# A change to a kernel

A Trainium2 kernel in raw Bass. Each change is traced through the code before it is run; then its result is given, and at the end why.

## The inputs

The reference program's inputs, by name, type and shape:

~~~text
x: float32 [8, 256, 1024]
itok_B_0_23: int32 [8]
L0_cond_W: float32 [1024, 1024]
L0_cond_b: float32 [1024]
L0_cond_lora_As: float32 [32, 1024, 16]
L0_cond_lora_Bs: float32 [32, 16, 1024]
L0_ffn_gate_Wq: int32 [2752, 512]
L0_ffn_up_Wq: int32 [2752, 512]
L0_ffn_down_Wq: int32 [1024, 1376]
L0_ffn_gate_scale: float32 [2752, 16]
L0_ffn_gate_zero: float32 [2752, 16]
L0_ffn_up_scale: float32 [2752, 16]
L0_ffn_up_zero: float32 [2752, 16]
L0_ffn_down_scale: float32 [1024, 43]
L0_ffn_down_zero: float32 [1024, 43]
~~~

## The kernel

This version passes the check below. Lines that stand in the diff are not repeated here, as marked.

~~~python
from contextlib import ExitStack
import concourse.bass as bass
from concourse import mybir
F32 = mybir.dt.float32
F32R = mybir.dt.float32r
I32 = mybir.dt.int32
ALU = mybir.AluOpType
ACT = mybir.ActivationFunctionType
ds = bass.ds
P = 128
D = 1024
KT = D // P
MB = KT // 2
NT = 512
BT = 256
R = 16
HALVES = 2
TN = 2
HT = TN * NT
INTER = 2752
PAIRS = INTER // (2 * P)
NPAIR = PAIRS + 1
TAIL = INTER - PAIRS * 2 * P
LASTM = TAIL - P
TAILJ = TAIL // 2
GROUPS = 16
LORA_SCALE = 2.0
SLOTS = 32
X_CHUNKS = 4
UNITS = TN * KT
GU = NPAIR * 4
UP = GU - TN
DN = TN * KT
DH = NPAIR * DN
SP_PAIR = 6
STEPS = 4 + PAIRS * SP_PAIR + 2
CR = 4
def build(nc, xT, idx, wT, bias, loraA, loraB, guq, gusz, dq, dsz, out):
    ctx = ExitStack()
    with ctx:
        def sb(name, shape, dt):
            return ctx.enter_context(nc.sbuf_tensor(name, shape, dt))
        def pb(name, shape):
            return ctx.enter_context(nc.psum_tensor(name, shape, F32))
        def sem(name):
            return ctx.enter_context(nc.semaphore(name))
        Ch = sb("Ch", [P, KT, HT], F32R)
        Cl = sb("Cl", [P, KT, HT], F32R)
        acc = sb("acc", [P, KT, HT], F32)
        Wh = sb("Wh", [P, 2, 2 * D], F32R)
        Wl = sb("Wl", [P, 2, 2 * D], F32R)
        Hh = sb("Hh", [P, 2 * TN * HT], F32R)
        Hl = sb("Hl", [P, 2 * TN * HT], F32R)
        raw = sb("raw", [P, 2, D], I32)
        sz = sb("sz", [P, 2, 2, 2, P], F32)
        rawd = sb("rawd", [P, D], I32)
        szd = sb("szd", [P, 2, D], F32)
        tmp = sb("tmp", [P, 2, D], F32)
        sg = sb("sg", [P, 2, NT], F32)
# ... lines 60 to 80 stand in the diff
        w_high = sem("w_high")
        lh_high = sem("lh_high")
        c_high = sem("c_high")
# ... lines 84 to 89 stand in the diff
        b_split = sem("b_split")
        w_split = sem("w_split")
        lh_split = sem("lh_split")
        c_split = sem("c_split")
        gu_split = sem("gu_split")
        wd_split = sem("wd_split")
        h_split = sem("h_split")
        unpacked = sem("unpacked")
        centered = sem("centered")
        scaled = sem("scaled")
        silu_done = sem("silu_done")
        hf_done = sem("hf_done")
        added = sem("added")
        lora_mm = sem("lora_mm")
        c_mm = sem("c_mm")
        g_mm = sem("g_mm")
        u_mm = sem("u_mm")
        d_mm = sem("d_mm")
# ... lines 108 to 115 stand in the diff
            return t[:, TN * HT + tile * D:TN * HT + (tile + 1) * D]
        def h_part(t, tile, n, p0=0, p1=P):
            return t[p0:p1, tile * HT + n * NT:tile * HT + (n + 1) * NT]
        def step(j, i):
            return 4 + j * SP_PAIR + i
        @block.sync
        def _(sp):
            sp.dma_start(bcol[:, :], bias).then_inc(bias_in, 16)
            def load_gate_up(half, T, slot):
                sp.dma_start(raw[:, slot, :], guq[ds(T, 1), :, :].rearrange("t p n -> (t p) n"))\
                    .then_inc(gu_in[slot], 16)
                sp.dma_start(sz[:, slot, :, :, :].rearrange("p z g n -> p (z g n)"),
                             gusz[ds(T, 1), :, :].rearrange("t g n -> (t g) n").unsqueeze(1)
                             .broadcast_to([GROUPS, P // GROUPS, 4 * P])).then_inc(gu_in[slot], 16)
            def load_down(T):
                sp.dma_start(rawd[:, :], dq[ds(T, 1), :, :].rearrange("t p n -> (t p) n")).then_inc(d_in, 16)
                sp.dma_start(szd[:, :, :].rearrange("p z n -> p (z n)"),
# ... lines 133 to 177 stand in the diff
                sp.wait_ge(b_split, half * TN + TN)
                load_down(0)
                sp.wait_ge(stored, half * 64 + 16)
                for n in range(TN):
                    sp.dma_start(acc[:, :, n * NT:(n + 1) * NT],
                                 xT[ds(half * TN + n, 1), :, :].rearrange("t p (k c) -> (t p) k c", k=KT))\
                        .then_inc(acc_in[n], 16)
                with sp.Fori(0, PAIRS) as j:
                    for t in range(2):
                        sp.wait_ge(scaled, half * STEPS + j * SP_PAIR + 2 * t + 2 + CR)
                        load_gate_up(half, j * 2 + 2 + t, t)
                    sp.wait_ge(scaled, half * STEPS + step(j, 2) + CR)
                    load_down(j + 1)
                sp.wait_ge(scaled, half * STEPS + step(PAIRS, 1) + CR)
# ... lines 192 to 259 stand in the diff
                    round_q(step(j, 0), wd_part(Hh, 0), tmp[:, 0, :])
                    sigmoid(j, 0)
                    round_q(step(j, 1), wd_part(Hh, 1), tmp[:, 1, :])
                    round_h(j, 0)
                    sigmoid(j, 1)
                    round_h(j, 1)
                    act.wait_ge(u_mm, half * UP + j * 4 + 2)
                    round_gate_up(step(j, 2), 0)
                    sigmoid(j, 2)
                    round_h(j, 2)
                    sigmoid(j, 3)
                    round_h(j, 3)
                    act.wait_ge(u_mm, half * UP + j * 4 + 4)
                    round_gate_up(step(j, 4), 1)
                j = PAIRS
                act.wait_ge(d_mm, half * DH + j * DN + CR)
                round_q(step(j, 0), wd_part(Hh, 0), tmp[:, 0, :])
                sigmoid(j, 0)
                round_h(j, 0)
                round_q(step(j, 1), wd_part(Hh, 1), tmp[:, 1, :])
# ... lines 280 to 297 stand in the diff
            dve.sem_inc(wd_split, CR)
# ... lines 299 to 306 stand in the diff
                    for i, (p0, p1, packed, high) in enumerate(parts):
                        dst = tmp[p0:p1, q, :].bitcast(I32)
                        if high:
                            ins = dve.tensor_scalar(dst, packed, 4, 15, ALU.arith_shift_right, ALU.bitwise_and)
                        else:
                            ins = dve.tensor_scalar(dst, packed, 15, None, ALU.bitwise_and)
                        if i == len(parts) - 1:
                            ins.then_inc(unpacked, 1)
                    dve.wait_ge(unpacked, half * STEPS + v + 1)
                    dve.tensor_tensor(shape(tmp[:, q, :]), shape(tmp[:, q, :].bitcast(I32)), zeros, ALU.subtract)\
                       .then_inc(centered, 1)
                    dve.wait_ge(centered, half * STEPS + v + 1)
                    dve.tensor_tensor(shape(tmp[:, q, :]), shape(tmp[:, q, :]), scales, ALU.mult).then_inc(scaled, 1)
                def dequantise_gate_up(v, slot, nib, landed, tmp_read):
                    if nib == 0:
                        dve.wait_ge(gu_in[slot], landed)
                    zs = [sz[:, slot, i, :, :].unsqueeze(2).broadcast_to([P, 2, MB, P]) for i in range(2)]
# ... lines 324 to 378 stand in the diff
                    s = u % 2
                    dve.wait_ge(sig_done, half * GU + j * 4 + u + 1)
                    dve.tensor_tensor(sg[:, s, :], pg[:, s, 0, :], sg[:, s, :], ALU.mult).then_inc(silu_done, 1)
                    dve.wait_ge(u_mm, half * UP + j * 4 + u + 1)
                    dve.wait_ge(silu_done, half * GU + j * 4 + u + 1)
                    dve.tensor_tensor(hf[:, s, :], pg[:, s, 1, :], sg[:, s, :], ALU.mult).then_inc(hf_done, 1)
                def low_h(j, u):
                    dve.wait_ge(h_high, half * GU + j * 4 + u + 1)
                    low(h_part(Hl, u // 2, u % 2), hf[:, u % 2, :], f(h_part(Hh, u // 2, u % 2)), h_split)
                def add(j, n, m):
                    i = n * KT + m
                    if m == 0:
                        dve.wait_ge(acc_in[n], (half + 1) * 16)
                    dve.wait_ge(d_mm, half * DH + j * DN + i + 1 + CR)
                    a = acc[:, m, n * NT:(n + 1) * NT]
                    dve.tensor_tensor(a, a, pd[:, i % 4, :], ALU.add).then_inc(added, 1)
# ... lines 395 to 403 stand in the diff
                    low_h(j, 0)
                    landed = (half * NPAIR + j + 2) * 32
                    dequantise_gate_up(step(j, 2), 0, 0, landed, (wd_split, half * 2 * NPAIR + 2 * j + 1 + CR))
                    dequantise_gate_up(step(j, 3), 0, 1, landed, (wd_split, half * 2 * NPAIR + 2 * j + 2 + CR))
                    make_h(j, 1)
# ... lines 409 to 416 stand in the diff
                    low_h(j, 3)
                    for n in range(TN):
                        for m in range(KT):
                            add(j, n, m)
                            if n == 0 and m < 2:
                                low_gate_up(step(j, 4 + m), 1, m)
# ... lines 423 to 435 stand in the diff
                dve.wait_ge(scaled, half * STEPS + STEPS + CR)
                dve.memset(szd[:, :, :], 0.0).then_inc(szd_zero, 1)
                for n in range(TN):
                    i = half * GU + j * 4 + 2 + n + 1
                    dve.wait_ge(sig_done, i)
                    dve.tensor_tensor(sg[0:LASTM, n, :], pg[0:LASTM, n, 0, :], sg[0:LASTM, n, :], ALU.mult)\
                       .then_inc(silu_done, 1)
                    dve.wait_ge(silu_done, i)
                    dve.wait_ge(u_copied, half * TN + n + 1)
                    dve.tensor_tensor(hf[0:LASTM, n, :], hf[0:LASTM, n, :], sg[0:LASTM, n, :], ALU.mult)\
                       .then_inc(hf_done, 1)
                    dve.wait_ge(h_high, i)
                    low(h_part(Hh, 1, n, LASTM, P), hf[0:LASTM, n, :], f(h_part(Hh, 1, n, 0, LASTM)), h_split)
                for n in range(TN):
                    for m in range(KT):
                        add(j, n, m)
# ... lines 452 to 500 stand in the diff
                        pe.matmul(o, wh, Cl[:, k, cs], start=False, stop=False)
                        last = pe.matmul(o, wl, Ch[:, k, cs], start=False, stop=(k == KT - 1))
                    return last
                def gate_up_unit(j, t, n):
                    u = t * TN + n
                    pe.wait_ge(h_split, half * GU + j * 4 + u - 1 + CR)
                    if t == 0:
                        pe.wait_ge(c_split, half * UNITS + (n + 1) * KT)
                    project(j, t, n, 0).then_inc(g_mm, 1)
                    project(j, t, n, 1).then_inc(u_mm, 1)
                def down(j, terms):
                    for n in range(TN):
                        pe.wait_ge(h_split, half * GU + j * 4 + 3 + n + CR)
                        if n == 0:
                            pe.wait_ge(wd_split, half * 2 * NPAIR + j * 2 + 2 + CR)
                        for m in range(KT):
                            i = n * KT + m
                            pe.wait_ge(added, half * DH + j * DN + i - 3 + CR)
                            for a, (w, h, tile) in enumerate(terms):
                                lo = TN * HT + tile * D + m * P
                                last = pe.matmul(pd[:, i % 4, :], w[:, lo:lo + P], h_part(h, tile, n),
                                                 start=(a == 0), stop=(a == len(terms) - 1))
                            last.then_inc(d_mm, 1)
                with pe.Fori(0, PAIRS) as j:
                    for t in range(2):
                        for n in range(TN):
                            gate_up_unit(j, t, n)
                    down(j, [(w, h, t) for t in range(2) for w, h in ((Hh, Hh), (Hh, Hl), (Hl, Hh))])
                j = PAIRS
                for n in range(TN):
                    gate_up_unit(j, 0, n)
                for n in range(TN):
                    pe.wait_ge(h_split, half * GU + j * 4 + 2 + n - 1 + CR)
                    project(j, 1, n, 0).then_inc(g_mm, 1)
                down(j, [(Hh, Hh, 0), (Hh, Hl, 0), (Hl, Hh, 0), (Hh, Hh, 1), (Hl, Hh, 1)])
def kernel(x, itok_B_0_23, L0_cond_W, L0_cond_b, L0_cond_lora_As, L0_cond_lora_Bs,
           L0_ffn_gate_Wq, L0_ffn_up_Wq, L0_ffn_down_Wq, L0_ffn_gate_scale, L0_ffn_gate_zero,
           L0_ffn_up_scale, L0_ffn_up_zero, L0_ffn_down_scale, L0_ffn_down_zero):
    import numpy as np
    import concourse.bacc as bacc
    from concourse.bass_utils import run_bass_kernel_spmd
    def c_rows(a):
        a = a.reshape(*a.shape[:-1], GROUPS, MB, 8, 2)
        lead = tuple(range(a.ndim - 4))
        return a.transpose(*lead, *(len(lead) + i for i in (3, 1, 0, 2)))
    def inter_tiles(a):
        main = a[:PAIRS * 2 * P].reshape(PAIRS, P, 2, -1).transpose(0, 2, 1, 3).reshape(2 * PAIRS, P, -1)
        tail = a[PAIRS * 2 * P:].reshape(TAILJ, 2, -1)
        return [*main, np.concatenate([tail[:, 0], tail[:P - TAILJ, 1]]), tail[P - TAILJ:, 1]]
    def gate_up(g, u):
        g, u = inter_tiles(g), inter_tiles(u)
        last = np.concatenate([g[-1], u[-1]])
        return np.stack([np.stack([a, b]) for a, b in zip(g[:-1], u[:-1])] + [np.stack([last, last])])
    x = np.asarray(x)
    xT = x.reshape(HALVES * TN, NT, KT, P).transpose(0, 3, 2, 1).reshape(HALVES * TN, P, KT * NT)
    W = np.asarray(L0_cond_W)
    wT = c_rows(W.T).reshape(KT, P, 2 * MB, P).transpose(2, 1, 0, 3).reshape(KT, P, D)
    bias = c_rows(np.asarray(L0_cond_b)).reshape(KT, P).T
    loraA = np.asarray(L0_cond_lora_As).reshape(SLOTS, KT, P, R).transpose(0, 2, 1, 3).reshape(SLOTS, P, KT * R)
    loraB = c_rows(np.asarray(L0_cond_lora_Bs)).reshape(SLOTS, R, D)
    guq = gate_up(np.asarray(L0_ffn_gate_Wq), np.asarray(L0_ffn_up_Wq))
    guq = guq.reshape(-1, 2, P, GROUPS, MB, 8).transpose(0, 3, 5, 1, 4, 2).reshape(-1, P, D)
    gz = gate_up(np.asarray(L0_ffn_gate_zero), np.asarray(L0_ffn_up_zero))
    gs = gate_up(np.asarray(L0_ffn_gate_scale), np.asarray(L0_ffn_up_scale))
    gusz = np.stack([gz, gs], axis=1).transpose(0, 4, 1, 2, 3).reshape(-1, GROUPS, 4 * P)
    dqT = np.asarray(L0_ffn_down_Wq).T
    tail = dqT[PAIRS * P:]
    dq = np.concatenate([dqT[:PAIRS * P].reshape(PAIRS, P, D),
                         np.concatenate([tail, tail[:P - TAILJ]])[None],
                         np.concatenate([tail[P - TAILJ:], tail[P - TAILJ:]])[None]])
    z, s = np.asarray(L0_ffn_down_zero).T, np.asarray(L0_ffn_down_scale).T
    zs = np.stack([z, s], axis=1).reshape(-1, 2 * D)
    t = 4 * PAIRS
    dsz = np.concatenate([zs[:t].reshape(PAIRS, 4, 2 * D), np.stack([zs[t], zs[t + 1], zs[t + 2], zs[t]])[None],
                          np.stack([zs[t + 1], zs[t + 2], zs[t + 1], zs[t + 2]])[None]])
    nc = bacc.Bacc("TRN2", target_bir_lowering=False, num_devices=1)
    arrays = {"xT": xT, "idx": np.asarray(itok_B_0_23).reshape(1, -1), "wT": wT, "bias": bias, "loraA": loraA,
              "loraB": loraB, "guq": guq, "gusz": gusz, "dq": dq, "dsz": dsz}
    arrays = {n: np.ascontiguousarray(a) for n, a in arrays.items()}
    args = [nc.dram_tensor(n, a.shape, mybir.dt.from_np(a.dtype), kind="ExternalInput").ap()
            for n, a in arrays.items()]
    out = nc.dram_tensor("outT", xT.shape, F32, kind="ExternalOutput").ap()
    build(nc, *args, out)
    r = run_bass_kernel_spmd(nc, [arrays], core_ids=[0])
    y = r.results[0]["outT"].reshape(HALVES * TN, P, KT, NT)
    return y.transpose(0, 3, 2, 1).reshape(x.shape)
~~~

## The check

Each version is built for the chip and then run in the instruction-level simulator with its race detector on. The run must end, and the outputs must be finite and agree with the reference within bounds. A version can fail by a data race, a semaphore race, a deadlock, NaN or inf, wrong values, a read of memory that it has not written, or a refusal by the build. The simulator fills memory that was never written with NaN and refuses most reads of bytes that still belong to an earlier tile.

## Change 1, to the kernel above

~~~diff
--- before.py
+++ after.py
@@ -60,21 +60,21 @@
         hf = sb("hf", [P, 2, NT], F32)
         lh = sb("lh", [P, NT], F32R)
         araw = sb("araw", [P, 2, KT * R], F32)
-        Ah = sb("Ah", [P, 2, KT * R], F32R)
-        Al = sb("Al", [P, 2, KT * R], F32R)
+        A = sb("A", [P, 2 * KT, 3 * R], F32R)
         bcol = sb("bcol", [P, KT], F32)
         pg = pb("pg", [P, 2, 2, NT])
         pd = pb("pd", [P, 4, NT])
-        x_in = [sem(f"x_in{q}") for q in range(2)]
+        x_in = [sem(f"x_in{c}") for c in range(X_CHUNKS)]
         w_in = [sem(f"w_in{q}") for q in range(2)]
         gu_in = [sem(f"gu_in{q}") for q in range(2)]
         d_in = sem("d_in")
-        lora_in = sem("lora_in")
+        a_in = sem("a_in")
+        b_in = sem("b_in")
         acc_in = [sem(f"acc_in{n}") for n in range(TN)]
         bias_in = sem("bias_in")
         stored = sem("stored")
         szd_zero = sem("szd_zero")
-        lh_zero = sem("lh_zero")
+        lora_zero = sem("lora_zero")
         x_high = sem("x_high")
         a_high = sem("a_high")
         b_high = sem("b_high")
@@ -84,6 +84,7 @@
         q_high = sem("q_high")
         h_high = sem("h_high")
         sig_done = sem("sig_done")
+        set_loaded = sem("set_loaded")
         u_copied = sem("u_copied")
         x_split = sem("x_split")
         a_split = sem("a_split")
@@ -108,8 +109,12 @@
         block = ctx.enter_context(nc.Block())
         def f(ap):
             return ap.bitcast(F32)
-        def x_part(t, c):
-            return t[:, c * 2 * NT:(c + 1) * 2 * NT]
+        x_raw = [tmp[:, 0, :], tmp[:, 1, :], sg[:, :, :].rearrange("p s n -> p (s n)"),
+                 hf[:, :, :].rearrange("p s n -> p (s n)")]
+        def x_part(n, c):
+            if n == 0 and c == 0:
+                return Wl[:, 0, D:2 * D], Wl[:, 1, D:2 * D]
+            return tuple(t[:, c * 2 * NT:(c + 1) * 2 * NT] for t in (Hh, Hl))
         def gu_part(t, slot, v):
             return t[:, slot, :].rearrange("p (g v n) -> p g v n", g=2, v=2)[:, :, v, :]
         def wd_part(t, tile):
@@ -133,45 +138,55 @@
                              dsz[ds(T, 1), :, :].rearrange("t g n -> (t g) n").unsqueeze(1)
                              .broadcast_to([4, P // 4, 2 * D])).then_inc(d_in, 16)
             with sp.Fori(0, HALVES) as half:
-                for n in range(TN):
-                    nt = half * TN + n
-                    adapters = [sp.value_load(idx[0:1, ds(nt * 2 + b, 1)], min_val=0, max_val=SLOTS - 1)
-                                for b in range(2)]
-                    def load_x(c):
-                        if c >= 2 or n > 0:
-                            sp.wait_ge(x_split, half * 2 * X_CHUNKS + n * X_CHUNKS + c - 1)
-                        else:
-                            sp.wait_ge(wd_split, half * 2 * NPAIR + CR)
-                        sp.dma_start(tmp[:, c % 2, :],
-                                     xT[ds(nt, 1), :, c * 2 * NT:(c + 1) * 2 * NT].rearrange("t p n -> (t p) n"))\
-                            .then_inc(x_in[c % 2], 16)
-                    def load_w(o):
-                        i = n * KT + o
-                        if i >= 2:
-                            sp.wait_ge(w_split, half * UNITS + i - 1)
-                        else:
-                            sp.wait_ge(scaled, half * STEPS + CR)
-                        sp.dma_start(f(raw[:, o % 2, :]), wT[o, :, :]).then_inc(w_in[o % 2], 16)
-                    load_x(0)
-                    load_x(1)
+                def load_x(n, c):
+                    if n > 0:
+                        sp.wait_ge(x_split, half * 2 * X_CHUNKS + c + 1)
+                    elif c < 2:
+                        sp.wait_ge(wd_split, half * 2 * NPAIR + CR)
+                    else:
+                        sp.wait_ge(h_split, half * GU + CR)
+                    sp.dma_start(x_raw[c], xT[ds(half * TN + n, 1), :, c * 2 * NT:(c + 1) * 2 * NT]
+                                 .rearrange("t p n -> (t p) n")).then_inc(x_in[c], 16)
+                def load_w(n, o):
+                    i = n * KT + o
+                    if i >= 2:
+                        sp.wait_ge(w_split, half * UNITS + i - 1)
+                    else:
+                        sp.wait_ge(scaled, half * STEPS + CR)
+                    sp.dma_start(f(raw[:, o % 2, :]), wT[o, :, :]).then_inc(w_in[o % 2], 16)
+                def load_a(n):
                     if n > 0:
                         sp.wait_ge(a_split, half * TN + n)
+                    for b in range(2):
+                        sp.dma_start(araw[:, b, :], loraA[ds(adapters[n * 2 + b], 1), :, :]
+                                     .rearrange("s p n -> (s p) n")).then_inc(a_in, 16)
+                def load_b(n):
+                    if n > 0:
                         sp.wait_ge(b_split, half * TN + n)
                     else:
                         sp.wait_ge(szd_zero, half + 1)
                     for b in range(2):
-                        slot = adapters[b]
-                        sp.dma_start(araw[:, b, :], loraA[ds(slot, 1), :, :].rearrange("s p n -> (s p) n"))\
-                            .then_inc(lora_in, 16)
-                        for r in (0, 32, 64):
-                            sp.dma_start(szd[r:r + R, b, :], loraB[ds(slot, 1), :, :].rearrange("s p n -> (s p) n"))\
-                                .then_inc(lora_in, 16)
-                    load_w(0)
-                    load_w(1)
-                    load_x(2)
-                    load_x(3)
-                    for o in range(2, KT):
-                        load_w(o)
+                        for r in range(0, P, 32):
+                            sp.dma_start(szd[r:r + R, b, :], loraB[ds(adapters[n * 2 + b], 1), :, :]
+                                         .rearrange("s p n -> (s p) n")).then_inc(b_in, 16)
+                load_x(0, 0)
+                adapters = [sp.value_load(idx[0:1, ds(half * TN * 2 + b, 1)], min_val=0, max_val=SLOTS - 1)
+                            for b in range(TN * 2)]
+                load_a(0)
+                load_w(0, 0)
+                for c in range(1, X_CHUNKS):
+                    load_x(0, c)
+                load_b(0)
+                for o in range(1, 4):
+                    load_w(0, o)
+                for c in range(X_CHUNKS):
+                    load_x(1, c)
+                load_a(1)
+                load_b(1)
+                for o in range(4, KT):
+                    load_w(0, o)
+                for o in range(KT):
+                    load_w(1, o)
                 for t in range(2):
                     sp.wait_ge(w_split, half * UNITS + UNITS - 1 + t)
                     load_gate_up(half, t, t)
@@ -192,68 +207,107 @@
                 load_down(NPAIR)
         @block.gpsimd
         def _(pool):
-            pool.memset(f(lh[:, :]), 0.0).then_inc(lh_zero, 1)
+            pool.memset(f(lh[:, :]), 0.0).then_inc(lora_zero, 1)
+            pool.memset(f(A[:, :, :]), 0.0).then_inc(lora_zero, 1)
+            pool.sem_inc(stored, 16)
+            with pool.Fori(0, HALVES) as half:
+                for n in range(TN):
+                    for q in range(2):
+                        pool.wait_ge(added, half * DH + PAIRS * DN + n * KT + (q + 1) * 4 + CR)
+                        pool.wait_ge(added, CR)
+                        pool.dma_start(out[ds(half * TN + n, 1), :, q * 4 * NT:(q + 1) * 4 * NT]
+                                       .rearrange("t p (k c) -> (t p) k c", k=4),
+                                       acc[:, q * 4:(q + 1) * 4, n * NT:(n + 1) * NT]).then_inc(stored, 16)
+            pool.wait_ge(stored, HALVES * 64 + 16)
         @block.scalar
         def _(act):
-            act.sem_inc(stored, 16)
-            act.wait_ge(bias_in, 16)
-            act.wait_ge(lh_zero, 1)
-            def round_to(dst, src, done):
-                act.activation(dst, src, ACT.Copy).then_inc(done, 1)
+            act.wait_ge(lora_zero, 2)
+            act.activation(sg[0:1, 0, 0:1], f(lh[0:1, 0:1]), ACT.Sigmoid).then_inc(set_loaded, 1)
+            act.wait_ge(set_loaded, 1)
+            def round_to(dst, src, done, by=1):
+                act.activation(dst, src, ACT.Copy).then_inc(done, by)
             with act.Fori(0, HALVES) as half:
-                for n in range(TN):
-                    def round_x(c):
-                        if c == 0 and n == 0:
+                def round_x(n, c):
+                    if n == 0:
+                        if c == 0:
+                            act.wait_ge(g_mm, half * GU + CR)
+                        elif c == 1:
                             act.wait_ge(d_mm, half * DH + CR)
-                        elif c == 0:
-                            act.wait_ge(c_mm, half * UNITS + n * KT)
-                        act.wait_ge(x_in[c % 2], (half * 2 * TN + n * 2 + c // 2 + 1) * 16)
-                        round_to(x_part(Hh, c), tmp[:, c % 2, :], x_high)
-                    def round_w(o):
-                        i = n * KT + o
-                        if i >= 2:
-                            act.wait_ge(c_mm, half * UNITS + i - 1)
-                        act.wait_ge(w_in[o % 2], (half * KT + i // 2 + 1) * 16)
-                        round_to(Wh[:, o % 2, 0:D], f(raw[:, o % 2, :]), w_high)
-                    def evac(o, m):
-                        act.wait_ge(c_mm, half * UNITS + m * KT + o + 1)
-                        act.activation(Ch[:, o, m * NT:(m + 1) * NT], pd[:, o % 4, :], ACT.Identity,
-                                       bias=bcol[:, o:o + 1]).then_inc(c_high, 1)
-                    round_x(0)
+                    elif c == 1:
+                        act.wait_ge(c_mm, half * UNITS + KT)
+                    act.wait_ge(x_in[c], (half * TN + n + 1) * 16)
+                    round_to(x_part(n, c)[0], x_raw[c], x_high)
+                def round_w(n, o):
+                    i = n * KT + o
+                    if i >= 2:
+                        act.wait_ge(c_mm, half * UNITS + i - 1)
+                    elif i == 0:
+                        act.wait_ge(g_mm, half * GU + CR)
+                    act.wait_ge(w_in[o % 2], (half * KT + i // 2 + 1) * 16)
+                    round_to(Wh[:, o % 2, 0:D], f(raw[:, o % 2, :]), w_high)
+                def round_a(n):
                     if n > 0:
-                        evac(KT - 1, n - 1)
-                    round_x(1)
-                    act.wait_ge(lora_in, (half * TN + n + 1) * 128)
-                    round_to(Ah[:, :, :], araw[:, :, :], a_high)
-                    round_x(2)
-                    round_x(3)
-                    round_w(0)
-                    round_w(1)
+                        act.wait_ge(lora_mm, half * TN + n)
+                    act.wait_ge(a_in, (half * TN + n + 1) * 32)
+                    round_to(A[:, :, 0:R], araw[:, :, :].rearrange("p b (k r) -> p (b k) r", r=R), a_high)
+                def round_b(n):
+                    act.wait_ge(b_in, (half * TN + n + 1) * 128)
                     for b in range(2):
-                        round_to(Wh[0:96, b, D:2 * D], szd[0:96, b, :], b_high)
+                        round_to(Wh[:, b, D:2 * D], szd[:, b, :], b_high)
+                def evac(n, o):
+                    act.wait_ge(c_mm, half * UNITS + n * KT + o + 1)
+                    act.activation(Ch[:, o, n * NT:(n + 1) * NT], pd[:, o % 4, :], ACT.Identity,
+                                   bias=bcol[:, o:o + 1]).then_inc(c_high, 1)
+                def evac_lora(n):
                     act.wait_ge(lora_mm, half * TN + n + 1)
-                    for r in (0, 64):
-                        act.activation(lh[r:r + R, :].rearrange("p (b n) -> p b n", b=2), pg[0:R, 0, :, 0:BT],
+                    for r, of in ((0, 0), (64, 0), (96, 32)):
+                        act.activation(lh[r:r + R, :].rearrange("p (b n) -> p b n", b=2), pg[of:of + R, 0, :, 0:BT],
                                        ACT.Copy, scale=LORA_SCALE).then_inc(lh_high, 1)
-                    for o in range(KT - 1):
-                        evac(o, n)
-                        if o + 2 < KT:
-                            round_w(o + 2)
+                round_x(0, 0)
+                round_a(0)
+                round_w(0, 0)
+                for c in range(1, X_CHUNKS):
+                    round_x(0, c)
+                round_b(0)
+                round_w(0, 1)
+                evac_lora(0)
+                act.wait_ge(bias_in, 16)
+                for o in range(KT - 2):
+                    evac(0, o)
+                    round_w(0, o + 2)
+                    if o == 3:
+                        round_x(1, 0)
+                        round_a(1)
+                evac(0, KT - 2)
+                round_w(1, 0)
+                for c in range(1, X_CHUNKS):
+                    round_x(1, c)
+                evac(0, KT - 1)
+                round_b(1)
+                round_w(1, 1)
+                evac_lora(1)
+                for o in range(KT - 2):
+                    evac(1, o)
+                    round_w(1, o + 2)
+                evac(1, KT - 2)
                 def round_q(v, dst, src):
                     act.wait_ge(scaled, half * STEPS + v + 1 + CR)
-                    round_to(dst, src, q_high)
+                    round_to(dst, src, q_high, 2)
                 def round_gate_up(v0, t):
                     for v in range(2):
                         round_q(v0 + v, gu_part(Wh, t, v), tmp[:, v, :].rearrange("p (g n) -> p g n", g=2))
                 def sigmoid(j, u):
-                    act.wait_ge(g_mm, half * GU + j * 4 + u + 1)
+                    act.wait_ge(g_mm, half * GU + j * 4 + u + 1 + CR)
                     act.activation(sg[:, u % 2, :], pg[:, u % 2, 0, :], ACT.Sigmoid).then_inc(sig_done, 1)
                 def round_h(j, u):
                     act.wait_ge(hf_done, half * GU + j * 4 + u + 1)
                     round_to(h_part(Hh, u // 2, u % 2), hf[:, u % 2, :], h_high)
-                act.wait_ge(c_mm, half * UNITS + UNITS)
-                round_gate_up(0, 0)
-                evac(KT - 1, TN - 1)
+                for g in range(2):
+                    act.wait_ge(c_mm, half * UNITS + UNITS - 1 + g)
+                    for v in range(2):
+                        act.wait_ge(scaled, half * STEPS + v + 1 + CR)
+                        round_to(gu_part(Wh, 0, v)[:, g, :], tmp[:, v, g * NT:(g + 1) * NT], q_high)
+                evac(1, KT - 1)
                 round_gate_up(2, 1)
                 with act.Fori(0, PAIRS) as j:
                     act.wait_ge(d_mm, half * DH + j * DN + CR)
@@ -280,18 +334,11 @@
                 sigmoid(j, 1)
                 round_h(j, 1)
                 for n in range(TN):
-                    act.wait_ge(g_mm, half * GU + j * 4 + 2 + n + 1)
+                    act.wait_ge(g_mm, half * GU + j * 4 + 2 + n + 1 + CR)
                     act.activation(sg[0:LASTM, n, :], pg[0:LASTM, n, 0, :], ACT.Sigmoid).then_inc(sig_done, 1)
                     act.activation(hf[0:LASTM, n, :], pg[LASTM:P, n, 0, :], ACT.Copy).then_inc(u_copied, 1)
                     act.wait_ge(hf_done, half * GU + j * 4 + 2 + n + 1)
                     round_to(h_part(Hh, 1, n, 0, LASTM), hf[0:LASTM, n, :], h_high)
-                for n in range(TN):
-                    for q in range(2):
-                        act.wait_ge(added, half * DH + PAIRS * DN + n * KT + (q + 1) * 4 + CR)
-                        act.dma_start(out[ds(half * TN + n, 1), :, q * 4 * NT:(q + 1) * 4 * NT]
-                                      .rearrange("t p (k c) -> (t p) k c", k=4),
-                                      acc[:, q * 4:(q + 1) * 4, n * NT:(n + 1) * NT]).then_inc(stored, 16)
-            act.wait_ge(stored, HALVES * 64 + 16)
         @block.vector
         def _(dve):
             dve.sem_inc(scaled, CR)
@@ -299,8 +346,8 @@
             dve.sem_inc(added, CR)
             dve.sem_inc(h_split, CR)
             dve.memset(szd[:, :, :], 0.0).then_inc(szd_zero, 1)
-            def low(dst, src, high, done):
-                dve.tensor_tensor(dst, src, high, ALU.subtract).then_inc(done, 1)
+            def low(dst, src, high, done, by=1):
+                dve.tensor_tensor(dst, src, high, ALU.subtract).then_inc(done, by)
             with dve.Fori(0, HALVES) as half:
                 def dequantise(v, parts, zeros, scales, shape, q, tmp_read):
                     dve.wait_ge(*tmp_read)
@@ -324,55 +371,76 @@
                     dequantise(v, [(0, P, raw[:, slot, :], nib == 0)], zs[0], zs[1],
                                lambda a: a.rearrange("p (g m c) -> p g m c", g=2, m=MB), nib, tmp_read)
                 def low_gate_up(v, t, nib):
-                    dve.wait_ge(q_high, half * STEPS + v + 1)
+                    dve.wait_ge(q_high, half * 2 * STEPS + 2 * v + 2)
                     low(gu_part(Wl, t, nib), tmp[:, nib, :].rearrange("p (g n) -> p g n", g=2),
-                        f(gu_part(Wh, t, nib)), gu_split)
+                        f(gu_part(Wh, t, nib)), gu_split, 2)
                 def low_wd(v, tile):
-                    dve.wait_ge(q_high, half * STEPS + v + 1)
+                    dve.wait_ge(q_high, half * 2 * STEPS + 2 * v + 2)
                     low(wd_part(Hl, tile), tmp[:, tile, :], f(wd_part(Hh, tile)), wd_split)
                 def flat(a):
                     return a
-                for n in range(TN):
-                    def low_x(c):
-                        dve.wait_ge(x_high, half * 2 * X_CHUNKS + n * X_CHUNKS + c + 1)
-                        low(x_part(Hl, c), tmp[:, c % 2, :], f(x_part(Hh, c)), x_split)
-                    def low_w(o):
-                        dve.wait_ge(w_high, half * UNITS + n * KT + o + 1)
-                        low(Wl[:, o % 2, 0:D], f(raw[:, o % 2, :]), f(Wh[:, o % 2, 0:D]), w_split)
-                    def low_c(o, m):
-                        dve.wait_ge(c_high, half * UNITS + m * KT + o + 1)
-                        dve.scalar_tensor_tensor(Cl[:, o, m * NT:(m + 1) * NT], pd[:, o % 4, :],
-                                                 bcol[:, o:o + 1], f(Ch[:, o, m * NT:(m + 1) * NT]),
-                                                 op0=ALU.add, op1=ALU.subtract).then_inc(c_split, 1)
-                    low_x(0)
-                    if n > 0:
-                        low_c(KT - 1, n - 1)
-                    low_x(1)
+                def low_x(n, c):
+                    dve.wait_ge(x_high, half * 2 * X_CHUNKS + n * X_CHUNKS + c + 1)
+                    high, rest = x_part(n, c)
+                    low(rest, x_raw[c], f(high), x_split)
+                def low_w(n, o):
+                    dve.wait_ge(w_high, half * UNITS + n * KT + o + 1)
+                    low(Wl[:, o % 2, 0:D], f(raw[:, o % 2, :]), f(Wh[:, o % 2, 0:D]), w_split)
+                def low_a(n):
                     dve.wait_ge(a_high, half * TN + n + 1)
-                    low(Al[:, :, :], araw[:, :, :], f(Ah[:, :, :]), a_split)
-                    low_x(2)
-                    low_x(3)
-                    low_w(0)
-                    low_w(1)
+                    low(A[:, :, 2 * R:3 * R], araw[:, :, :].rearrange("p b (k r) -> p (b k) r", r=R),
+                        f(A[:, :, 0:R]), a_split)
+                def low_b(n):
                     dve.wait_ge(b_high, (half * TN + n + 1) * 2)
                     low(Wh[64:64 + R, :, D:2 * D], szd[64:64 + R, :, :], f(Wh[64:64 + R, :, D:2 * D]), b_split)
-                    dve.wait_ge(lh_high, (half * TN + n + 1) * 2)
+                def low_lora(n):
+                    dve.wait_ge(lh_high, (half * TN + n + 1) * 3)
                     dve.scalar_tensor_tensor(lh[32:32 + R, :].rearrange("p (b n) -> p b n", b=2),
                                              pg[0:R, 0, :, 0:BT], LORA_SCALE,
                                              f(lh[0:R, :]).rearrange("p (b n) -> p b n", b=2),
                                              op0=ALU.mult, op1=ALU.subtract).then_inc(lh_split, 1)
-                    for o in range(KT - 1):
-                        low_c(o, n)
-                        if o + 2 < KT:
-                            low_w(o + 2)
+                def low_c(n, o):
+                    dve.wait_ge(c_high, half * UNITS + n * KT + o + 1)
+                    dve.scalar_tensor_tensor(Cl[:, o, n * NT:(n + 1) * NT], pd[:, o % 4, :],
+                                             bcol[:, o:o + 1], f(Ch[:, o, n * NT:(n + 1) * NT]),
+                                             op0=ALU.add, op1=ALU.subtract).then_inc(c_split, 1)
+                low_x(0, 0)
+                low_a(0)
+                low_w(0, 0)
+                for c in range(1, X_CHUNKS):
+                    low_x(0, c)
+                low_b(0)
+                low_w(0, 1)
+                low_lora(0)
+                for o in range(KT - 2):
+                    low_c(0, o)
+                    low_w(0, o + 2)
+                    if o == 3:
+                        low_x(1, 0)
+                        low_a(1)
+                low_c(0, KT - 2)
+                low_w(1, 0)
+                for c in range(1, X_CHUNKS):
+                    low_x(1, c)
+                low_c(0, KT - 1)
+                low_b(1)
+                low_w(1, 1)
+                low_lora(1)
+                for o in range(KT - 2):
+                    low_c(1, o)
+                    low_w(1, o + 2)
                 first = (half * NPAIR + 1) * 32
-                dequantise_gate_up(0, 0, 0, first, (x_split, (half + 1) * 2 * X_CHUNKS - 1))
-                dequantise_gate_up(1, 0, 1, first, (x_split, (half + 1) * 2 * X_CHUNKS))
-                low_gate_up(0, 0, 0)
-                low_gate_up(1, 0, 1)
-                low_c(KT - 1, TN - 1)
-                dequantise_gate_up(2, 1, 0, first, (gu_split, half * GU + 1))
-                dequantise_gate_up(3, 1, 1, first, (gu_split, half * GU + 2))
+                dequantise_gate_up(0, 0, 0, first, (x_split, half * 2 * X_CHUNKS + X_CHUNKS + 1))
+                low_c(1, KT - 2)
+                dequantise_gate_up(1, 0, 1, first, (x_split, half * 2 * X_CHUNKS + X_CHUNKS + 2))
+                for g in range(2):
+                    for v in range(2):
+                        dve.wait_ge(q_high, half * 2 * STEPS + g * 2 + v + 1)
+                        low(gu_part(Wl, 0, v)[:, g, :], tmp[:, v, g * NT:(g + 1) * NT],
+                            f(gu_part(Wh, 0, v)[:, g, :]), gu_split)
+                low_c(1, KT - 1)
+                dequantise_gate_up(2, 1, 0, first, (gu_split, half * 2 * GU + 3))
+                dequantise_gate_up(3, 1, 1, first, (gu_split, half * 2 * GU + 4))
                 low_gate_up(2, 1, 0)
                 low_gate_up(3, 1, 1)
                 def make_h(j, u):
@@ -395,9 +463,9 @@
                 with dve.Fori(0, PAIRS) as j:
                     dve.wait_ge(d_in, (half * (NPAIR + 1) + j + 1) * 32)
                     dequantise(step(j, 0), [(0, P, rawd[:, :], True)], szd[:, 0, :], szd[:, 1, :], flat, 0,
-                               (gu_split, half * GU + j * 4 + 3))
+                               (gu_split, half * 2 * GU + j * 8 + 6))
                     dequantise(step(j, 1), [(0, P, rawd[:, :], False)], szd[:, 0, :], szd[:, 1, :], flat, 1,
-                               (gu_split, half * GU + j * 4 + 4))
+                               (gu_split, half * 2 * GU + j * 8 + 8))
                     low_wd(step(j, 0), 0)
                     low_wd(step(j, 1), 1)
                     make_h(j, 0)
@@ -409,8 +477,8 @@
                     low_h(j, 1)
                     low_gate_up(step(j, 2), 0, 0)
                     low_gate_up(step(j, 3), 0, 1)
-                    dequantise_gate_up(step(j, 4), 1, 0, landed, (gu_split, half * GU + j * 4 + 5))
-                    dequantise_gate_up(step(j, 5), 1, 1, landed, (gu_split, half * GU + j * 4 + 6))
+                    dequantise_gate_up(step(j, 4), 1, 0, landed, (gu_split, half * 2 * GU + j * 8 + 10))
+                    dequantise_gate_up(step(j, 5), 1, 1, landed, (gu_split, half * 2 * GU + j * 8 + 12))
                     make_h(j, 2)
                     low_h(j, 2)
                     make_h(j, 3)
@@ -423,13 +491,13 @@
                 j = PAIRS
                 dve.wait_ge(d_in, (half * (NPAIR + 1) + j + 1) * 32)
                 dequantise(step(j, 0), [(0, TAILJ, rawd[0:TAILJ, :], True), (TAILJ, P, rawd[TAILJ:P, :], False)],
-                           szd[:, 0, :], szd[:, 1, :], flat, 0, (gu_split, half * GU + GU - 1))
+                           szd[:, 0, :], szd[:, 1, :], flat, 0, (gu_split, half * 2 * GU + 2 * GU - 2))
                 low_wd(step(j, 0), 0)
                 make_h(j, 0)
                 low_h(j, 0)
                 dve.wait_ge(d_in, (half * (NPAIR + 1) + j + 2) * 32)
                 dequantise(step(j, 1), [(0, P, rawd[:, :], False)], szd[:, 0, :], szd[:, 1, :], flat, 1,
-                           (gu_split, half * GU + GU))
+                           (gu_split, half * 2 * GU + 2 * GU))
                 low_wd(step(j, 1), 1)
                 make_h(j, 1)
                 low_h(j, 1)
@@ -452,49 +520,64 @@
         @block.tensor
         def _(pe):
             pe.sem_inc(d_mm, CR)
+            pe.sem_inc(g_mm, CR)
             with pe.Fori(0, HALVES) as half:
+                def lora_in(n, c):
+                    for k in (2 * c, 2 * c + 1):
+                        for b in range(2):
+                            cols = slice((k % 2) * NT + b * BT, (k % 2) * NT + (b + 1) * BT)
+                            xh, xl = (t[:, cols] for t in x_part(n, c))
+                            pe.matmul(pg[0:3 * R, 0, b, 0:BT], A[:, b * KT + k, :], xh, start=(k == 0), stop=False)
+                            last = pe.matmul(pg[0:3 * R, 0, b, 0:BT], A[:, b * KT + k, :], xl, start=False,
+                                             stop=(k == KT - 1))
+                    return last
+                def lora_out(m):
+                    for b in range(2):
+                        pe.matmul(pd[:, m % 4, b * BT:(b + 1) * BT], Wh[:, b, D + m * P:D + (m + 1) * P],
+                                  lh[:, b * BT:(b + 1) * BT], start=False, stop=False)
+                def cond_unit(n, m, c):
+                    for k in (2 * c, 2 * c + 1):
+                        wh, wl = (t[:, m % 2, k * P:(k + 1) * P] for t in (Wh, Wl))
+                        xh, xl = (t[:, (k % 2) * NT:(k % 2 + 1) * NT] for t in x_part(n, c))
+                        if k == KT - 1:
+                            lora_out(m)
+                        pe.matmul(pd[:, m % 4, :], wh, xh, start=(k == 0), stop=False)
+                        pe.matmul(pd[:, m % 4, :], wh, xl, start=False, stop=False)
+                        last = pe.matmul(pd[:, m % 4, :], wl, xh, start=False, stop=(k == KT - 1))
+                    return last
                 for n in range(TN):
                     pe.wait_ge(h_split, half * GU + CR)
-                    for k in range(KT):
-                        if k % 2 == 0:
-                            pe.wait_ge(x_split, half * 2 * X_CHUNKS + n * X_CHUNKS + k // 2 + 1)
-                        if k == 0:
-                            pe.wait_ge(a_split, half * TN + n + 1)
-                        for b in range(2):
-                            o = pg[0:R, 0, b, 0:BT]
-                            cols = slice(k * NT + b * BT, k * NT + (b + 1) * BT)
-                            ah, al = (t[:, b, k * R:(k + 1) * R] for t in (Ah, Al))
-                            pe.matmul(o, ah, Hh[:, cols], start=(k == 0), stop=False)
-                            pe.matmul(o, ah, Hl[:, cols], start=False, stop=False)
-                            last = pe.matmul(o, al, Hh[:, cols], start=False, stop=(k == KT - 1))
-                    last.then_inc(lora_mm, 1)
-                    for m in range(KT):
+                    pe.wait_ge(a_split, half * TN + n + 1)
+                    for c in range(X_CHUNKS):
+                        pe.wait_ge(x_split, half * 2 * X_CHUNKS + n * X_CHUNKS + c + 1)
+                        last = lora_in(n, c)
+                        if c == X_CHUNKS - 1:
+                            last.then_inc(lora_mm, 1)
+                            cond_unit(n, 0, c - 1)
+                            pe.wait_ge(b_split, half * TN + n + 1)
+                            pe.wait_ge(lh_split, half * TN + n + 1)
+                            cond_unit(n, 0, c).then_inc(c_mm, 1)
+                        elif c < X_CHUNKS - 2:
+                            if c == 0:
+                                pe.wait_ge(w_split, half * UNITS + n * KT + 1)
+                                if n == 0:
+                                    pe.wait_ge(added, half * DH + CR)
+                                else:
+                                    pe.wait_ge(c_split, half * UNITS + n * KT - 3)
+                            cond_unit(n, 0, c)
+                    for m in range(1, KT):
                         i = n * KT + m
-                        if i < 4:
-                            pe.wait_ge(added, half * DH + CR)
-                        else:
+                        if i >= 4:
                             pe.wait_ge(c_split, half * UNITS + i - 3)
                         pe.wait_ge(w_split, half * UNITS + i + 1)
-                        o = pd[:, m % 4, :]
-                        for k in range(KT):
-                            wh, wl = (t[:, m % 2, k * P:(k + 1) * P] for t in (Wh, Wl))
-                            xs = slice(k * NT, (k + 1) * NT)
-                            if k == KT - 1:
-                                if m == 0:
-                                    pe.wait_ge(b_split, half * TN + n + 1)
-                                    pe.wait_ge(lh_split, half * TN + n + 1)
-                                for b in range(2):
-                                    pe.matmul(pd[:, m % 4, b * BT:(b + 1) * BT], Wh[0:96, b, D + m * P:D + (m + 1) * P],
-                                              lh[0:96, b * BT:(b + 1) * BT], start=False, stop=False)
-                            pe.matmul(o, wh, Hh[:, xs], start=(k == 0), stop=False)
-                            pe.matmul(o, wh, Hl[:, xs], start=False, stop=False)
-                            last = pe.matmul(o, wl, Hh[:, xs], start=False, stop=(k == KT - 1))
+                        for c in range(X_CHUNKS):
+                            last = cond_unit(n, m, c)
                         last.then_inc(c_mm, 1)
                 def project(j, t, n, g):
                     o = pg[:, n, g, :]
                     for k in range(KT):
                         if g == 0 and n == 0 and k % MB == 0:
-                            pe.wait_ge(gu_split, half * GU + j * 4 + t * 2 + k // MB + 1)
+                            pe.wait_ge(gu_split, half * 2 * GU + j * 8 + t * 4 + (k // MB + 1) * 2)
                         wh, wl = (w[:, t, g * D + k * P:g * D + (k + 1) * P] for w in (Wh, Wl))
                         cs = slice(n * NT, (n + 1) * NT)
                         pe.matmul(o, wh, Ch[:, k, cs], start=(k == 0), stop=False)
~~~

### Trace

1. The diff, hunk by hunk.
- Declarations: `Ah`, `Al` become `A` [P,16,48]; `x_in` has four semaphores; `lora_in` splits into `a_in`, `b_in`; `lora_zero` and `set_loaded` are new.
- Views: `x_raw` maps x chunks 0..3 to `tmp[:,0]`, `tmp[:,1]`, `sg`, `hf`; `x_part(0,0)` moves to `Wl[:, 0/1, D:2D]`.
- sync: loads reordered; a fourth copy of B at partitions 96..111.
- gpsimd: memset of `A`; output stores move here.
- scalar: dummy Sigmoid into `sg[0:1, 0, 0:1]`; new round order; `q_high` counts by 2; `g_mm` offset by CR.
- vector: matching low order; `gu_split` counts by 2.
- tensor: `lora_in` with 48 output rows interleaved with `cond_unit`; lora output over 128 partitions.

2. Space, per partition in bytes. Ch, Cl, acc 98,304; Wh, Wl 32,768; Hh, Hl 32,768; raw 8,192; sz 4,096; rawd 4,096; szd 8,192; tmp 8,192; sg 4,096; hf 4,096; lh 2,048; araw 1,024; A 3,072; bcol 32. The sum is 210,976, against the roughly 208 KiB (212,992) that the Trainium skill's SBUF page gives as usable. It fits. PSUM remains 4 + 4 banks.

3. Meaning of `A`. Columns 0..15 hold the high part, 16..31 the pool's zeros, 32..47 the low part. So pg rows 0..15 are Ah·x and rows 32..47 are Al·x. `((0, 0), (64, 0), (96, 32))` puts Ah·x at lh 0 and 64, and Al·x at 96; DVE puts the residue at 32. Wh rows 0, 32, 96 hold the high part of B, row 64 its low part. The sum is the same product. Are the other rows finite? `szd` is memset before `load_b` (`szd_zero`, half + 1), and lh is memset; both are zero there. `act.wait_ge(lora_zero, 2)` orders the pool's two memsets before ACT, and through `a_high` and `a_split` before DVE and PE.

4. Counters. PAIRS = 10, NPAIR = 11, GU = 44, STEPS = 66. `gu_split` per half: four single increments, two by 2, then 10 × 8, giving 88 = 2·GU. Project j=0, t=0 waits for 2 at k<4 (g0v0, g0v1) and 4 at k≥4 (all of slot 0); j=5, t=1 waits 46 and 48; j=10, t=1 waits 86 and 88. `q_high` per half: 4 + 4 + 60·2 + 2·2 = 132 = 2·STEPS; step v=2 waits 6. `g_mm` starts at 4 and gains 44 per half; sigmoid adds CR. `b_in` gains 2·4·16 = 128 per n, `a_in` 32, `lh_high` 3. All agree.

5. Does half 1's x in `Wl[:, 0, D:2D]` overrun gate/up weights? `round_x(0, 0)` waits g_mm ≥ 48, every gate projection of half 0. The last up projections of slots 0 and 1 were issued before the final `project(j, 1, n, 0)`, and the TensorE page says matmuls complete in program order. Closed by `act.wait_ge(g_mm, half * GU + CR)`. `Hh` writes follow `act.wait_ge(d_mm, half * DH + CR)`.

6. PSUM in the interleaving. `lora_in` writes banks pg[0,0] and pg[0,1]; unit 0 writes pd bank 0. Each group starts once per bank, at k=0. For n=1 unit 8 waits c_split ≥ 5, so unit 4 is out of bank 0; unit 15 waits 12, so unit 11 is out of bank 3. Lora n=1 follows a_split 2, which DVE gives after `low_lora(0)`. No bank is shared between live accesses.

7. Deadlock over order? SP issues w 0..3, then x of n=1 (x_split 1..4), then a(1), b(1), then w 4..7. ACT's `round_w(0, 4)` comes after `evac(0, 2)`, by which time w_split 3 is reachable. At the half's end, DVE dequantises step 0, does `low_c(1, 6)`, step 1; ACT has `evac(1, 6)` first, then waits scaled 1 and 2, then c_mm 16. PE's unit 15 needs w_split 16 and c_split 12, both earlier. No cycle.

8. Reuse of raw buffers by x. `x_raw[2]` is all of `sg`. For half 1, `load_x(0, 2)` waits h_split ≥ 48, which follows every use of sg and hf in half 0. For n=1, x_split half·8 + c + 1 follows the earlier chunk's readers. What of half 0, n=0, c=2? The wait is `sp.wait_ge(h_split, half * GU + CR)`, that is h_split ≥ 4, met by DVE's opening `dve.sem_inc(h_split, CR)`.

9. Who else touches sg at that time? ACT's preamble:
`act.wait_ge(lora_zero, 2)`
`act.activation(sg[0:1, 0, 0:1], f(lh[0:1, 0:1]), ACT.Sigmoid).then_inc(set_loaded, 1)`
It writes 4 bytes at partition 0, sg slot 0, element 0. The load `sp.dma_start(x_raw[2], ...)` writes all partitions and 1,024 elements of sg, so the bytes overlap.
Is there an edge between them? `set_loaded` is waited for only on ACT itself. That orders the Sigmoid before `round_x(0, 2)`, which reads sg, but not before the DMA write.

10. Trace SP from its start to this DMA: bias DMA, no wait; `load_x(0,0)` waits wd_split ≥ 4 (DVE); value loads; `load_a(0)`, no wait; `load_w(0,0)` waits scaled ≥ 4 (DVE); `load_x(0,1)` waits wd_split ≥ 4 again; `load_x(0,2)` waits h_split ≥ 4 (DVE). DVE's four increments come first on its queue, before any wait. No ACT or pool increment is in this history.
In the other direction, ACT waits only for `lora_zero`, so it does not follow the DMA's completion either. The Sigmoid comes after two pool memsets and, per the ScalarE page, a table load of over a microsecond, so it may land before, during or after the DMA. If after, x element [0,0] of chunk 2 would be 0.5. The two writes are unordered on the first trip.

11. Remaining places. `hf` has no such early writer. The pool's stores wait added up to all eight units of each n, and the acc reload waits stored half·64 + 16, i.e. 80 in half 1, matching 16 + 4·16. `araw` in half 1 is loaded with no own wait, but SP has already passed wd_split ≥ 26, after `low_a(1)`. The first slot-0 gate/up round waits c_mm 15 for the weights and 16 for B, matching the last readers, units 14 and 15.

12. Weighing. Counts, space, arithmetic and queue order agree. One fault remains: the dummy Sigmoid's write to `sg[0:1, 0, 0:1]` and SP's first load of chunk 2 into `sg` have no ordering edge, on every schedule. A race detector is expected to report these two writes early in half 0, ahead of any value comparison.

Verdict before the run: it fails with a data race (chance of passing: 5 in 100).

### Result

The version failed with a data race.

~~~text
RaceCondition: Single-core race (core 0)
WRITE(sg) without proper synchronization with prior op WRITE(sg) which is Activation instruction #1, but this WRITE is only synchronized with Activation instructions through #0. The current op is SDMA packets on HWDGE queue of SP (qSPDynamicHW) engines 0,1,2,3,4,5,6,7,8,9,10,11,12,13,14,15 (#6 on engine 0).
Prior Instruction I-452 : ACT Activation wait:S[lora_zero]>=2 out=[dt.float32@sg_set:[[1024, 1], [1, 1]]] in=[dt.float32@lh_set:[[512, 1], [1, 1]], 0, 1, 0] func=ActivationFunctionType.Sigmoid  update:S[set_loaded]++1
Current Instruction I-169 :  SP DMACopy out=[dt.float32@sg_set:[[1024, 128], [1, 1024]], R64[SP_bcreg0_lo:SP_bcreg0_hi]] in=[dt.float32@xT_set:R[SP_tmp_167][[4096, 128], [1, 1024]], R64[SP_bcreg0_lo:SP_bcreg0_hi]] queue=qSPDynamicHW mode=Copy oob_is_err=True cce_op=AluOpType.bypass single_packet=False ant_dge_precooked=True  update:S[x_in2]+=16
~~~

## Trying a fix

Steps 9 and 10 found this fault. The message's prior write, Activation instruction #1 (I-452), is the dummy Sigmoid; the current write I-169, updating `x_in2`, is `load_x(0, 2)`, synchronized with Activation only through #0. SP must wait for `set_loaded` at that load.

~~~diff
--- before.py
+++ after.py
@@ -145,4 +145,5 @@
                         sp.wait_ge(wd_split, half * 2 * NPAIR + CR)
                     else:
+                        sp.wait_ge(set_loaded, 1)
                         sp.wait_ge(h_split, half * GU + CR)
                     sp.dma_start(x_raw[c], xT[ds(half * TN + n, 1), :, c * 2 * NT:(c + 1) * 2 * NT]
~~~

The Sigmoid's completion raises `set_loaded` to 1, so the chunk 2 load into `sg` now follows its write. The count never changes again, so the repeated waits, including those for chunk 3 and half 1, pass. No cycle arises: the Sigmoid needs only the pool's two memsets, which wait for nothing. No bytes are added. What remains is a second fault hidden behind this early stop; the recounted semaphores and buffer reuses show none. Chance of passing: 90 in 100.

The patched version stopped with an error in the simulator.

~~~text
RuntimeError: Attempt to update semaphore #114 stored in software dma but it must start at 0 and instead its value is 16
~~~

### A second try, on top of the first

The `sg` race no longer appears; a second fault that it hid now shows. The message names semaphore #114, `stored`, updated by software DMA: it must start at 0 but holds 16. The change moved the output stores to the pool's queue, which the Trainium skill's DMA page calls SWDGE, and brought the priming along as `pool.sem_inc(stored, 16)`. That line alone gives the 16 before the first store. Priming let SP's `half * 64 + 16` pass in half 0. With the stores on the pool's queue, a repair must leave `stored` to the stores and still hold half 1's `acc` reload until half 0's four stores land. A separate `acc_free`, primed with 1 and raised after the pool waits for 64 more, does so without delaying SP's earlier loads. No other primed semaphore printed is updated by a DMA.

~~~diff
--- before.py
+++ after.py
@@ -74,4 +74,5 @@
         bias_in = sem("bias_in")
         stored = sem("stored")
+        acc_free = sem("acc_free")
         szd_zero = sem("szd_zero")
         lora_zero = sem("lora_zero")
@@ -194,5 +195,5 @@
                 sp.wait_ge(b_split, half * TN + TN)
                 load_down(0)
-                sp.wait_ge(stored, half * 64 + 16)
+                sp.wait_ge(acc_free, half + 1)
                 for n in range(TN):
                     sp.dma_start(acc[:, :, n * NT:(n + 1) * NT],
@@ -211,5 +212,5 @@
             pool.memset(f(lh[:, :]), 0.0).then_inc(lora_zero, 1)
             pool.memset(f(A[:, :, :]), 0.0).then_inc(lora_zero, 1)
-            pool.sem_inc(stored, 16)
+            pool.sem_inc(acc_free, 1)
             with pool.Fori(0, HALVES) as half:
                 for n in range(TN):
@@ -220,5 +221,6 @@
                                        .rearrange("t p (k c) -> (t p) k c", k=4),
                                        acc[:, q * 4:(q + 1) * 4, n * NT:(n + 1) * NT]).then_inc(stored, 16)
-            pool.wait_ge(stored, HALVES * 64 + 16)
+                pool.wait_ge(stored, half * 64 + 64)
+                pool.sem_inc(acc_free, 1)
         @block.scalar
         def _(act):
~~~

`stored` now starts at 0 and reaches 64 and 128 by the stores alone. SP waits for `acc_free` 1, then 2; the later increments follow those waits through `acc_in` and `added`, so no semaphore race arises. The pool's wait in half 1 also covers the kernel's end. The risk is that the detector may not carry the stores' completion through `sem_inc`, or that half 1 hides another fault; both seem small. Chance of passing: 85 in 100.

The patched version passed the check.

The second try's run confirms that `stored`, raised by the stores alone, and `acc_free` clear the software-DMA error; the patched version was not run on a chip. The patch cures both faults. No run tested the two `acc_free` increments apart.

The first try's "SP must wait for `set_loaded`" is too strict: a scratch destination that nothing else uses would also do. Its "show none" was false, since `stored` still failed. The second message gives only the number 114; that it is `stored` is read from the code, where the pool's DMAs raise no other semaphore. Given up: the opening Sigmoid's overlap with SP's loads from chunk 2 on.

## Why change 1 failed

The rule for `sg` comes from the race message: a write must be synchronised with another engine's earlier write of the same bytes. The Trainium skill's architecture overview agrees that engines run in parallel and meet only through semaphores. Before the change there was no opening Sigmoid, and x landed in `tmp`.

The rule for `stored` comes from the simulator's second message: a semaphore that a software DMA updates must start at 0; the skill's DMA page words it for any DMA's semaphore, which must be 0 at its first DMA use. Before the change ACT issued the stores, which that page calls HWDGE, and the same priming passed this check.

A chip could be harmed by the race too: a Sigmoid landing after the DMA leaves 0.5 in x, since `lh` is zero there. Which lands first there was not run.

The trace in hindsight. Steps 9 and 10 decided the race.

Step 7 is false in "then waits scaled 1 and 2": `half * STEPS + v + 1 + CR` gives 5 and 6 in half 0. Its conclusion of no cycle does not depend on that number. The other sums recount as written: 210,976 bytes, 88 for `gu_split`, 132 for `q_high`, 48 for `g_mm` and `h_split`.

Step 12 is false in "One fault remains". Step 1 notes that the output stores move to gpsimd, and step 11 counts 80 correctly as 16 + 4·16, but neither asks whether a semaphore raised by the pool's DMAs may start at 16. The first run stopped before that showed. The patched version replaces that wait with `acc_free`.

To carry over. When a change adds an instruction whose output is scratch, such as a dummy that loads an activation table, and another queue writes the same bytes, check that the later writer waits on a semaphore raised by the dummy's completion or by an instruction ordered after that completion, or that the scratch has bytes of its own. A wait met by another engine's opening increments orders nothing against it. Check too that a semaphore that software DMAs (the pool's queue) raise is 0 at their first use; in these runs the simulator refused the priming only once the stores were on the pool's queue.
